# A change to a kernel

A Trainium2 kernel in raw Bass. Each change is traced through the code before it is run; then its result is given, and at the end why.

## The kernel

This version passes the check below. Parts that the changes do not touch are left out, as marked.

~~~python
from contextlib import ExitStack
import numpy as np
import concourse.bass as bass
import concourse.mybir as mybir
from concourse.alu_op_type import AluOpType as ALU
F32 = mybir.dt.float32
F32R = mybir.dt.float32r
I32 = mybir.dt.int32
ACT = mybir.ActivationFunctionType
AX = mybir.AxisListType
P = 128
NB = 2
T = 512
HID = 512
KX = HID // P
NC = T // P
LN_EPS = 1e-5
H, HP, G = 128, 64, 8
# ... lines 19 to 26 left out
NH, NKV, HD = 16, 4, 64
LAT = NH * HD
MQ = LAT // P
MK = NKV * HD // P
RING = 3
RAW = 6
# ... lines 33 to 48 left out
TAPS = 3
VT = T // 2
V_COLS = 2 * 4 * VT
# ... lines 52 to 54 left out
def place_memory(nc, ctx, A):
    m = Names()
    m.A = A
    m.step_decay = nc.dram_tensor("step_decay", (TILES, 2 * T), F32, kind="Internal").ap()
    m.mixed = nc.dram_tensor("mixed", (N_C2 // 2, P, 512), F32, kind="Internal").ap()
    m.chunk_decay = nc.dram_tensor("chunk_decay", (TILES, 2 * LATER), F32, kind="Internal").ap()
    def sb(name, shape, dt=F32, scope=ctx):
        return scope.enter_context(nc.sbuf_tensor(name, shape, dt))
# ... lines 63 to 79 left out
    m.xn = sb("xn", [P, KX, T])
    m.std = sb("std", [P, T])
    m.rstd = sb("rstd", [P, T])
    with ExitStack() as scope:
        m.CT = sb("CT", [P, G, T], scope=scope)
        m.Btok = sb("Btok", [P, G, NC, P], scope=scope)
        m.GT = sb("GT", [P, G, NC, P], scope=scope)
        m.dtt = sb("dtt", [P, NC, H], scope=scope)
        m.yacc = sb("yacc", [P, 2, T], scope=scope)
# ... lines 89 to 94 stand in the diff
        m.gate = sb("gate", [P, 2, T], scope=scope)
        m.Xk = sb("Xk", [P, NC, 2, HP], scope=scope)
# ... lines 97 to 99 left out
        with ExitStack() as inner:
            m.dtx = sb("dtx", [P, 11, T], scope=inner)
            m.adt_tok = sb("adt_tok", [P, NC - 1, H], scope=inner)
            m.BT = sb("BT", [P, G, T], scope=inner)
            m.jp = sb("jp", [P, PJ, TILES], scope=inner)
            m.bcp = sb("bcp", [P, 2 * G, 5], scope=inner)
            m.ea = sb("ea", [P, 1], scope=inner)
            m.dtw = sb("dtw", [P, KX, H], scope=inner)
            m.dtb = sb("dtb", [P, 1], scope=inner)
            m.alog = sb("alog", [P, 1], scope=inner)
        with ExitStack() as inner:
            m.Mm = sb("Mm", [P, 2, 2, T], scope=inner)
            m.Ce = sb("Ce", [P, 2, 2, LATER], scope=inner)
# ... lines 113 to 119 stand in the diff
        m.kph = sb("kph", [P, MK, T + 2], F32R, scope)
        m.kpl = sb("kpl", [P, MK, T + 2], F32R, scope)
# ... lines 122 to 127 left out
        m.att_b = sb("att_b", [P, 2 * (MQ + MK)], scope=scope)
# ... lines 129 to 132 left out
        m.kf = sb("kf", [P, MK, T], scope=scope)
        m.rq = sb("rq", [P, MQ, NC, 2], scope=scope)
        m.k_mean = sb("k_mean", [P, T], scope=scope)
# ... lines 136 to 143 stand in the diff
            m.qb, m.qsq = m.qb_qsq[:, 0:2, :], m.qb_qsq[:, 2:4, :]
            m.q1 = m.qb_qsq[:, :, :].rearrange("p (i two) t -> p i (two t)", two=2)
            m.nn = sb("nn", [P, T], scope=inner)
            m.rn = sb("rn", [P, T], scope=inner)
            m.ta = sb("ta", [P, T], scope=inner)
        with ExitStack() as inner:
            m.oh = sb("oh", [P, MQ, T], F32R, inner)
            m.ol = sb("ol", [P, MQ, T], F32R, inner)
            m.Pm = sb("Pm", [P, 4, 2, T], scope=inner)
            m.PT = sb("PT", [P, 2, 2, T], scope=inner)
            m.row_max = sb("row_max", [P, 4, 2], scope=inner)
            m.nmax = sb("nmax", [P, 4, 2], scope=inner)
            m.p_sum = sb("p_sum", [P, 4, 2], scope=inner)
# ... lines 157 to 173 left out
def place_semaphores(nc, ctx):
    s = Names()
    def sem(name):
        return ctx.enter_context(nc.semaphore(name))
# ... lines 178 to 188 left out
    s.ln_xn = sem("ln_xn")
# ... lines 190 to 197 left out
    s.tap = sem("tap")
    s.conv_ready = sem("conv_ready")
    s.bt_mm = sem("bt_mm")
    s.bt_copied = sem("bt_copied")
    s.g_mm = sem("g_mm")
    s.g_masked = sem("g_masked")
# ... lines 204 to 212 left out
    s.st_back = sem("st_back")
# ... lines 214 to 238 left out
    s.v_pool = sem("v_pool")
    s.v_hi = sem("v_hi")
# ... lines 241 to 247 stand in the diff
    s.qsq_ready = sem("qsq_ready")
    s.nm_mm = sem("nm_mm")
# ... lines 250 to 289 left out
    s.at_one = [s.xt_mm, s.x_ready, s.xd_ready, s.m_ready, s.st_mm, s.s_ready,
                s.y_mm, s.yd_ready, s.y_ready, s.y_acc, s.y_lo, s.y_sq, s.y_hi, s.gate_ready, s.scanned, s.ce_ready,
                s.ms_mm, s.sd_ready, s.rec_ready, s.out_scaled, s.ff_hh,
# ... lines 293 to 298 stand in the diff
    return s
def number(eng, i):
    return i if isinstance(i, int) else eng.snap(i)
def split3(pe, out, hi, lo, xhi, xlo, first, last):
    pe.matmul(out, hi, xlo, start=first, stop=False)
    pe.matmul(out, lo, xhi, start=False, stop=False)
# ... lines 305 to 334 left out
def source(m, n):
    if n in LATE_OUT:
        return m.A["wf"][LATE_OUT[n]]
    return m.A["wi0"][EARLY[n] if n in EARLY else n - BASE_FFN0] if ternary(n) else m.A["wf"][n]
# ... lines 339 to 342 left out
def up_tile(kind, f):
    if kind == 0 and f < 2:
        return (N_MAMBA - 1, N_MAMBA + 3)[f]
# ... lines 346 to 351 stand in the diff
    elif n >= RAW:
        sp.wait_ge(s.lo_ready, at.los + (lo_number(n - RAW) + RAW + 1))
    elif at.tiles and exact(n + N_ALL - RAW):
        sp.wait_ge(s.hi_ready, at.tiles + (n - RAW + 1))
    elif at.tiles:
        sp.wait_ge(s.lo_ready, at.los + (lo_number(n + N_ALL - RAW) - N_LO + RAW + 1))
    raw = m.raw[:, n % RAW, :]
    if ternary(n) or int4(n):
        raw = raw.bitcast(I32)
    sp.dma_start(raw, src).then_inc(s.w_loaded[n % RAW], 16)
def make_hi(act, m, s, at, n):
    act.wait_ge(s.w_used, at.tiles + (n + 1))
    if int4(n) and not down_tile(n):
        act.wait_ge(s.w_scaled, at.scaled + (scaled_number(n) + 1))
        src = m.w_f[:, n % RING, :]
    else:
        act.wait_ge(s.w_loaded[n % RAW], (at.rounds + (n // RAW + 1)) * 16)
        src = m.raw[:, n % RAW, :]
        if exact(n):
            src = src.bitcast(I32)
    act.activation(m.w_hi[:, n % RING, :], src, ACT.Copy).then_inc(s.hi_ready, 1)
def make_lo(pool, m, s, at, n):
    pool.wait_ge(s.hi_ready, at.tiles + (n + 1))
    src = m.w_f[:, n % RING, :] if int4(n) else m.raw[:, n % RAW, :]
    pool.tensor_tensor(m.w_lo[:, n % RING, :], src, m.w_hi[:, n % RING, :].bitcast(F32),
                       ALU.subtract).then_inc(s.lo_ready, 1)
def tile_split(pe, s, at, n):
    if exact(n):
        pe.wait_ge(s.hi_ready, at.tiles + (n + 1))
    else:
        pe.wait_ge(s.lo_ready, at.los + (lo_number(n) + RAW + 1))
def w_part(m, n, k):
    return m.w_hi[:, n % RING, k * P:(k + 1) * P], m.w_lo[:, n % RING, k * P:(k + 1) * P]
def project(pe, m, s, at, n, out, inputs=None):
    tile_split(pe, s, at, n)
    for k in range(KX):
        if inputs is not None:
            pe.wait_ge(s.ln_xl, inputs + (k + 1))
        hi, lo = w_part(m, n, k)
# ... lines 391 to 397 left out
def square(act, m, s, b, which, k):
    act.wait_ge(s.ln_xc, (b * 2 + which) * KX + (k + 1))
    act.activation(m.sq[:, k, :], m.xn[:, k, :], ACT.Square).then_inc(s.ln_sq, 1)
# ... lines 401 to 404 left out
def inverse_deviation(dve, m, s, b, which):
    dve.wait_ge(s.ln_sd, b * 2 + which + 1)
    dve.reciprocal(m.rstd[:, :], m.std[:, :]).then_inc(s.ln_rs, 1)
# ... lines 408 to 412 left out
def high_part(act, m, s, b, part, k):
    if part != 1:
        act.wait_ge(s.ln_xn, (b * 2 + part // 2) * KX + (k + 1))
    act.activation(m.xh[:, k, :], m.xn[:, k, :], ACT.Copy).then_inc(s.ln_xh, 1)
def low_part(dve, m, s, b, part, k):
    dve.wait_ge(s.ln_xh, (b * 3 + part) * KX + (k + 1))
    dve.tensor_tensor(m.xl[:, k, :], m.xn[:, k, :], m.xh[:, k, :].bitcast(F32), ALU.subtract).then_inc(s.ln_xl, 1)
def normalise(dve, m, s, b, part):
    dve.wait_ge(s.ln_rs, b * 2 + part // 2 + 1)
    for k in range(KX + 1):
        if k < KX:
            dve.tensor_tensor(m.xn[:, k, :], m.xn[:, k, :], m.rstd[:, :], ALU.mult).then_inc(s.ln_xn, 1)
        if k:
            low_part(dve, m, s, b, part, k - 1)
# ... lines 427 to 469 left out
def conv_dve(dve, s, bank, params, dst, i):
    dve.wait_ge(s.first_tap, i + 1)
    for k in range(3):
# ... lines 473 to 475 left out
        ins = dve.scalar_tensor_tensor(dst[:, shift:T], bank[:, 0:T - shift], params[:, k:k + 1],
# ... lines 477 to 501 left out
    at = At(act, b)
# ... lines 503 to 535 left out
    at = At(pe, b)
# ... lines 537 to 566 left out
    at = At(act, b)
# ... lines 568 to 618 left out
def bc_dve(dve, m, s, b):
# ... lines 620 to 624 left out
    def dt_step(i):
        if i == 1:
            dve.wait_ge(s.dt_mm, b + 1)
            dve.wait_ge(s.bc_loaded, (b + 1) * 80)
            dve.tensor_scalar(z, m.ps[:, BC_DT, :], m.dtb[:, 0:1], None, ALU.add).then_inc(s.dt_dve, 1)
            dve.wait_ge(s.dt_dve, done + 1)
            dve.scalar_tensor_tensor(nab, z, -1.0, z, ALU.mult, ALU.min).then_inc(s.dt_dve, 1)
        if i == 6:
            dve.wait_ge(s.dt_pool, pooled + 6)
            dve.scalar_tensor_tensor(dt, z, 0.0, sp2, ALU.max, ALU.add).then_inc(s.dt_dve, 1)
            dve.wait_ge(s.dt_dve, done + 3)
            dve.wait_ge(s.dt_act, acted + 1)
            dve.tensor_scalar(adt, dt, m.ea[:, 0:1], -1.0, ALU.mult, ALU.mult).then_inc(s.dt_dve, 1)
        if i == 7:
            dve.wait_ge(s.dt_dve, done + 4)
            dve.tensor_tensor_scan(cs, m.in_chunk[:, :], adt, 0.0, ALU.mult, ALU.add).then_inc(s.dt_dve, 1)
# ... lines 641 to 651 left out
def bc_pool(pool, m, s, b):
    at = At(pool, b)
# ... lines 654 to 657 left out
    u, w, lw, rw, d, e, sp, sp2 = (m.dtx[:, i, :] for i in (2, 3, 4, 9, 5, 6, 6, 7))
    adt, ex, th, den, num, rd, q, near, eL = (m.dtx[:, i, :] for i in (1, 3, 2, 7, 6, 0, 6, 9, 10))
    def dt_step(i):
        if i == 3:
            pool.wait_ge(s.dt_act, acted + 2)
            pool.tensor_scalar(w, u, 1.0, None, ALU.add).then_inc(s.dt_pool, 1)
            pool.wait_ge(s.dt_pool, pooled + 1)
            pool.tensor_scalar(d, w, 1.0, None, ALU.subtract).then_inc(s.dt_pool, 1)
            pool.wait_ge(s.dt_pool, pooled + 2)
            pool.tensor_tensor(e, u, d, ALU.subtract).then_inc(s.dt_pool, 1)
            pool.wait_ge(s.dt_act, acted + 3)
            pool.tensor_scalar(rw, rw, 0.5, 0.5, ALU.mult, ALU.add).then_inc(s.dt_pool, 1)
        if i == 5:
            pool.wait_ge(s.dt_pool, pooled + 4)
            pool.wait_ge(s.dt_act, acted + 4)
            pool.tensor_tensor(sp, e, rw, ALU.mult).then_inc(s.dt_pool, 1)
            pool.wait_ge(s.dt_pool, pooled + 5)
            pool.tensor_tensor(sp2, sp, lw, ALU.add).then_inc(s.dt_pool, 1)
        if i == 8:
            pool.wait_ge(s.dt_act, acted + 6)
            pool.tensor_scalar(den, th, -1.0, 1.0, ALU.mult, ALU.add).then_inc(s.dt_pool, 1)
            pool.tensor_scalar(num, th, 1.0, None, ALU.add).then_inc(s.dt_pool, 1)
            pool.tensor_scalar(near, adt, -1.0, None, ALU.is_gt).then_inc(s.dt_pool, 1)
        if i == 10:
            pool.wait_ge(s.dt_pool, pooled + 9)
            pool.wait_ge(s.dt_dve, done + 6)
            pool.tensor_tensor(q, num, rd, ALU.mult).then_inc(s.dt_pool, 1)
            pool.wait_ge(s.dt_pool, pooled + 10)
            pool.tensor_tensor(q, q, ex, ALU.subtract).then_inc(s.dt_pool, 1)
            pool.wait_ge(s.dt_pool, pooled + 11)
            pool.tensor_tensor(q, q, near, ALU.mult).then_inc(s.dt_pool, 1)
            pool.wait_ge(s.dt_pool, pooled + 12)
# ... lines 690 to 698 stand in the diff
        self.at, self.w0, self.n0, self.first_row = base.at, base.w0, base.n0, base.first_row
        self.J, self.N, self.conv = base.J, base.N, base.conv
        self.half, self.quarter = base.half, base.quarter
        self.k = k
        self.first = isinstance(j, int) and j == 0
        self.last = isinstance(j, int) and j == LAST
        self.new = not self.last or k < 8
# ... lines 706 to 710 left out
class Base:
    def __init__(self, eng, b, j):
        whole = isinstance(j, int)
        self.at = At(eng, b) if whole else At(eng, b, j, N_J)
        self.w0 = j * N_J if whole else 0
# ... lines 716 to 718 left out
        self.half = number(eng, b * (TILES // 2) + j * (NT // 2))
        self.quarter = number(eng, b * (TILES // 4) + j * (NT // 4))
        self.n0 = j * NT if whole else number(eng, j * NT)
        self.first_row = 0 if whole else number(eng, j * N_J)
def hs_no(o):
    return o.w0 + (16 + 2 * o.k if o.first and o.k < 2 else 14 + 3 * o.k)
def gate_no(o):
# ... lines 726 to 746 stand in the diff
    for j in range(NJ):
        base = Base(eng, b, j)
        for k in range(0 if j == 0 else 2, 11 if j == LAST else 10):
            step(Step(eng, b, j, k, base))
def tile_param(m, o, which, tile):
    n = o.n0 + tile
    return m.jp[:, which, n:n + 1] if isinstance(n, int) else m.jp[:, which, bass.ds(n, 1)]
def head_param(table, o, tile, r):
    n = (o.n0 + tile) * 2 + r
    return table[:, n:n + 1] if isinstance(n, int) else table[:, bass.ds(n, 1)]
def scan_pe(pe, m, s, b):
# ... lines 758 to 765 left out
    def states(o, k):
        pe.wait_ge(s.xd_ready, o.N + (o.k + 1))
        if o.first and o.k == 1:
            pe.wait_ge(s.bt_copied, (b + 1) * G)
# ... lines 770 to 791 left out
    def out_tile(o, k, chunks):
        n, t = out_no(o), k % NT
        if 0 in chunks:
            tile_split(pe, s, o.at, n)
            pe.wait_ge(s.y_lo, o.N + o.k)
            if o.first and o.k == 2:
                pe.wait_ge(s.g_masked, (b + 1) * G)
        hi, lo = m.w_hi[:, n % RING, :], m.w_lo[:, n % RING, :]
# ... lines 800 to 856 left out
def scan_act(act, m, s, b):
    def tap(o, k):
# ... lines 859 to 868 left out
    def silu(o, k):
        act.wait_ge(s.tap, (o.conv + (k + 1)) * 3)
        act.activation(m.hs[:, k % 2, :], m.hs[:, k % 2, :], ACT.Silu).then_inc(s.conv_ready, 1)
    def decay_x(o, k, c):
# ... lines 873 to 876 left out
        for r in range(2):
            ins = act.activation(m.Xd[:, c, r * HP:(r + 1) * HP], m.Xk[:, c, r, :], ACT.Copy,
                                 scale=head_param(m.to_end[:, c, :], o, k, r))
        if c == NC - 2:
            ins.then_inc(s.xd_ready, 1)
# ... lines 882 to 894 left out
    def step(o):
# ... lines 896 to 913 left out
        if o.new:
            if first_tile:
                b_copy(act, m, s, b, 7)
            make_hi(act, m, s, o.at, gate_no(o) + RING)
# ... lines 918 to 925 left out
        if o.last and i >= 8:
            for n in {8: (1, 2, 3), 9: (4, 5), 10: ()}[i]:
# ... lines 928 to 938 stand in the diff
        act.activation(m.sT[:, k, :], m.ps[:, OB + k, :], ACT.Copy)
def scan_dve(dve, m, s, b):
    def with_d(o, k):
        dve.wait_ge(s.y_mm, o.N + o.k)
        dve.scalar_tensor_tensor(m.ps[:, YB, :], m.hs[:, k % 2, :], tile_param(m, o, 5, k), m.ps[:, YB, :],
                                 ALU.mult, ALU.add).then_inc(s.yd_ready, 1)
    def gated(o, k):
        dve.wait_ge(s.yd_ready, o.N + o.k)
        dve.wait_ge(s.gate_ready, o.N + o.k)
        dve.tensor_tensor(m.ps[:, YB, :], m.ps[:, YB, :], m.gate[:, k % 2, :], ALU.mult).then_inc(s.y_ready, 1)
    def inputs(o, k):
# ... lines 950 to 952 left out
        dve.tensor_tensor(m.Xk[:, :, :, :], m.ps[:, GB, :].rearrange("p (c r d) -> p c r d", c=NC, r=2),
                          dt.unsqueeze(3).to_broadcast([P, NC, 2, HP]), ALU.mult).then_inc(s.x_ready, 1)
    def decays(o, k, r):
        if r == 0:
            dve.wait_ge(s.el_loaded[k % 2], (o.half + (k // 2 + 1)) * 16)
        dve.wait_ge(s.m_ready, o.N * 2 + (2 * k + r + 1))
        dve.tensor_tensor_scan(m.ps[:, LB, :], m.eL[:, k % 2, r * T:(r + 1) * T], m.ident4[:, :], 0.0,
                               ALU.mult, ALU.add).then_inc(s.scanned, 1)
    def decayed(o, k, r):
        dve.wait_ge(s.scanned, o.N * 2 + (2 * k + r + 2))
        if o.first and k < G and r == 0:
            dve.wait_ge(s.g_masked, b * G + (k + 1))
        dve.tensor_tensor(m.Mm[:, k % 2, r, :], m.ps[:, LB, :], m.GT[:, k % NT, :, :].rearrange("p c l -> p (c l)"),
                          ALU.mult).then_inc(s.m_ready, 1)
    def post(o, k):
        dve.wait_ge(s.y_hi, o.N + o.k)
        dve.scalar_tensor_tensor(m.yl[:, k % 2, :], m.ps[:, YB, :], tile_param(m, o, 6, k),
                                 m.yh[:, k % 2, :].bitcast(F32), ALU.mult, ALU.subtract).then_inc(s.y_lo, 1)
    def conv(o, k, tap):
# ... lines 972 to 974 left out
        else:
            dve.wait_ge(s.tap, i * 3 + tap)
        dve.scalar_tensor_tensor(m.hs[:, k % 2, 3 - tap:T], m.ps[:, HB, 0:T - (3 - tap)], tile_param(m, o, tap, k),
                                 m.hs[:, k % 2, 3 - tap:T], ALU.mult, ALU.add).then_inc(s.tap, 1)
    def carry(o, k):
        dve.wait_ge(s.st_mm, o.N + (o.k + 1))
        before = 3 * (o.k - 1) + 1
        dve.tensor_copy(m.Ss[:, 0, :], m.ps[:, YB, 0:P]).then_inc(s.s_ready, 1)
        dve.wait_ge(s.ec_loaded[k % 4], (o.quarter + (k // 4 + 1)) * 16)
        for c in (1, 2):
            dve.wait_ge(s.s_ready, o.N * 3 + (before + c))
            for r in range(2):
                cols = slice(r * HP, (r + 1) * HP)
                ins = dve.scalar_tensor_tensor(m.Ss[:, c, cols], m.Ss[:, c - 1, cols],
                                               m.eC[:, k % 4, r, c * P - 1:c * P],
                                               m.ps[:, YB, c * P + r * HP:c * P + (r + 1) * HP], ALU.mult, ALU.add)
            ins.then_inc(s.s_ready, 1)
# ... lines 992 to 994 left out
    def out_scaled(o, chunks):
# ... lines 996 to 1000 left out
        for c in chunks:
            dve.scalar_tensor_tensor(m.s_tok[:, c, :], m.ps[:, OB + c, :], m.r4[:, c:c + 1], m.s_tok[:, c, :],
                                     ALU.mult, ALU.add).then_inc(s.out_scaled, 1)
# ... lines 1004 to 1035 left out
    for k in range(1, KX, 2):
        dve.wait_ge(s.st_back, b * KX + (k + 1))
        dve.tensor_copy(m.sT[:, k, :], m.ps[:, OB + k, :])
def scan_pool(pool, m, s, b):
    def decayed_c(o, k):
# ... lines 1041 to 1045 left out
        pool.tensor_tensor(m.Ce[:, k % 2, :, :], m.CT[:, k % NT, P:T].unsqueeze(1).to_broadcast([P, 2, LATER]),
                           m.eC[:, k % 4, :, :], ALU.mult).then_inc(s.ce_ready, 1)
    def sum_squares(o, k):
        t = k % NT
        if t:
# ... lines 1051 to 1068 stand in the diff
            sum_squares(o, i - 2)
        if o.new:
# ... lines 1071 to 1076 left out
            make_lo(pool, m, s, o.at, out_no(o) + RING)
        if o.old and not o.last and i >= 8:
# ... lines 1079 to 1087 stand in the diff
        n = o.n0 + k
        row = m.step_decay[n:n + 1, :] if isinstance(n, int) else m.step_decay[bass.ds(n, 1), :]
# ... lines 1090 to 1092 left out
    def chunk_decay(o, k):
        n = o.n0 + k
        row = m.chunk_decay[n:n + 1, :] if isinstance(n, int) else m.chunk_decay[bass.ds(n, 1), :]
        if not (o.first and k < 4):
# ... lines 1097 to 1110 stand in the diff
    def step(o):
        i = o.k
        if o.new:
# ... lines 1114 to 1119 left out
        elif not o.first or i:
            for n in range(3):
# ... lines 1122 to 1130 stand in the diff
    return 0 if f == 0 else 2 + 3 * (f - 1)
class Stage:
    def __init__(self, eng, b, kind, i=0):
        self.at = At(eng, b, i, 6)
        self.b, self.kind = b, kind
# ... lines 1136 to 1146 left out
def ffn_times(pe, m, kind, n, out, k, xh, xl, first, last):
    hi, lo = w_part(m, n, k)
# ... lines 1149 to 1185 left out
        for which in range(2):
# ... lines 1187 to 1244 left out
def ffn_dve(dve, m, s, b, kind):
    def add_down(o, f):
        for k in range(KX):
# ... lines 1248 to 1252 left out
            if f == 0:
                ins = dve.tensor_scalar(m.fx[:, k, :], m.ps[:, FDN + k, :], scale, None, ALU.mult)
            else:
                dve.wait_ge(s.down_acc, o.d + ((f - 1) * KX + k + 1))
                ins = dve.scalar_tensor_tensor(m.fx[:, k, :], m.ps[:, FDN + k, :], scale, m.fx[:, k, :], ALU.mult, ALU.add)
            ins.then_inc(s.down_acc, 1)
    def stage(o, f, col):
# ... lines 1260 to 1269 left out
        dve.scalar_tensor_tensor(m.hf[:, f % 2, :], m.ps[:, FU + f % 2, :], column(m.fs, MF + col) if kind == 0 else 1.0,
                                 m.gs[:, f % 2, :], ALU.mult, ALU.mult).then_inc(s.ff_h, 1)
        dve.wait_ge(s.ff_hh, o.h + (f + 2))
        dve.tensor_tensor(m.hl[:, f % 2, :], m.hf[:, f % 2, :], m.hh[:, f % 2, :].bitcast(F32),
                          ALU.subtract).then_inc(s.ff_hl, 1)
# ... lines 1275 to 1286 left out
def residual(dve, m, s, b, kind, k):
    u = number(dve, (b * 2 + kind) * KX)
    x, mix, out = (m.fx, m.sT, m.sT) if kind == 0 else (m.sT, m.s2, m.xo)
    dve.wait_ge(s.fo_g, u + (k + 1))
    dve.tensor_tensor(m.gt[:, k, :], m.gg[:, k, :], mix[:, k, :], ALU.mult).then_inc(s.fo_gt, 1)
    dve.wait_ge(s.fo_gt, u + (k + 1))
    dve.tensor_tensor(out[:, k, :], m.gt[:, k, :], x[:, k, :], ALU.add).then_inc(s.fo_x, 1)
def ffn_pool(pool, m, s, b):
    kind = 1
# ... lines 1296 to 1305 left out
A_QKV = BASE_ATT
A_C1 = A_QKV + N_QKV
A_KC2 = A_C1 + N_C1
A_C2 = A_KC2 + N_KC2
A_WO = A_C2 + N_C2
PAD = TAPS - 1
# ... lines 1312 to 1318 left out
    return ap[:, i, k:k + T]
# ... lines 1320 to 1332 stand in the diff
    return flat[:, at:at + 4 * VT] if u is None else flat[:, at + u * VT:at + (u + 1) * VT]
# ... lines 1334 to 1341 left out
def att_pe(pe, m, s, b):
    at = At(pe, b)
    row = number(pe, b * NF)
    for i in range(N_QKV):
# ... lines 1346 to 1349 left out
        else:
            tile_split(pe, s, at, A_QKV)
            for k in range(KX):
                variance(pe, m, s, b, 1, k)
                pe.wait_ge(s.ln_xl, (b * 3 + 1) * KX + (k + 1))
                hi, lo = w_part(m, A_QKV, k)
# ... lines 1356 to 1366 left out
    for i in range(NF):
        if i < 2:
            pe.wait_ge(s.v_copied, b * 2 + 2)
        elif 4 <= i < 4 + MK:
            pe.wait_ge(s.c1_lo, b * MK + (i - 3))
        elif i >= 4 + MK:
            pe.wait_ge(s.q1_ready, b * MQ + (i - 3 - MK))
        xh, xl, t = (m.kph, m.kpl, i) if i < MK else (m.qph, m.qpl, i - MK)
        tile_split(pe, s, at, A_C1 + i)
        for k in range(TAPS):
            hi, lo = w_part(m, A_C1 + i, k)
# ... lines 1378 to 1384 left out
    def conv_q(t):
        for x in range(C2_PER):
            u, kh = divmod(x, 2)
# ... lines 1388 to 1390 left out
            for k in range(4):
# ... lines 1392 to 1394 left out
                hi, lo = w_part(m, n, k)
# ... lines 1396 to 1415 left out
    for t in range(MK):
        out = m.ps[:, B_CV + t, :]
        first_n = A_KC2 + 2 * t
        for x in range(MK * TAPS):
            if x % 4 == 0:
                tile_split(pe, s, at, first_n + x // 4)
            hi, lo = w_part(m, first_n + x // 4, x % 4)
# ... lines 1423 to 1432 left out
    first = number(pe, b * N_UNITS)
    pairs = number(pe, b * MQ)
    def scores(n):
# ... lines 1436 to 1440 left out
        for r in range(2):
            half = slice(r * HD, (r + 1) * HD)
# ... lines 1443 to 1475 left out
    for now, middle, late in in_units((0, 3, 4)):
# ... lines 1477 to 1488 left out
    for mt in range(KX):
        if mt == 2 and b + 1 < NB:
            variance0(pe, m, s, b + 1)
        if mt >= 2:
            pe.wait_ge(s.s2_copied, b * KX + (mt - 1))
        for half in range(2):
            n = A_WO + 2 * mt + half
            tile_split(pe, s, at, n)
            for k in range(4):
                t = 4 * half + k
                hi, lo = w_part(m, n, k)
                mm = split3(pe, m.ps[:, mt % 2, :], hi, lo, m.oh[:, t, :], m.ol[:, t, :], t == 0, t == MQ - 1)
            mm.then_inc(s.w_used, 1)
def att_prepare(act, m, s):
    for name, dst in (("cos", m.cos), ("sin", m.sin), ("rot", m.rot), ("blk", m.blk), ("causal", m.causal),
                      ("att_b", m.att_b), ("temp", m.temp)):
        act.dma_start(dst[:, :], m.A[name]).then_inc(s.att_loaded, 16)
def att_act(act, m, s, b):
    at = At(act, b)
    row = number(act, b * NF)
    for i in range(N_QKV):
# ... lines 1510 to 1513 left out
        elif i < NF:
# ... lines 1515 to 1517 left out
        make_hi(act, m, s, at, A_QKV + i + RING)
    act.wait_ge(s.att_loaded, (b + 1) * 16 * ATT_ARRAYS)
# ... lines 1520 to 1525 stand in the diff
        t = i - MK
# ... lines 1527 to 1535 left out
        make_hi(act, m, s, at, A_C1 + i + RING)
        if i < 2:
            act.wait_ge(s.mean_mm, b * 2 + (i + 1))
# ... lines 1539 to 1546 stand in the diff
        act.activation(m.vtok[:, :, v * P:(v + 1) * P], m.ps[:, B_V + v, :].rearrange("p (c d) -> p c d", c=NC),
                       ACT.Copy).then_inc(s.v_tok, 1)
# ... lines 1549 to 1551 left out
    def norm(count):
        act.wait_ge(s.nm_mm, count + 1)
        act.wait_ge(s.n_clamped, count + 1)
# ... lines 1555 to 1562 stand in the diff
        for k in range(C2_PER):
# ... lines 1564 to 1572 stand in the diff
    def exponentials(n):
        t, i = unit(n)
# ... lines 1575 to 1577 left out
        for r in range(2):
            ins = act.activation(m.Pm[:, n % 4, r, 0:(i + 1) * P], m.ps[:, B_S + 2 * (n % 2) + r, 0:(i + 1) * P], ACT.Exp,
                                 bias=m.nmax[:, n % 4, r:r + 1], scale=m.rq[:, t, i, r:r + 1], accum_out=m.p_sum[:, n % 4, r:r + 1])
        ins.then_inc(s.p_ready, 1)
# ... lines 1582 to 1591 left out
    for now, middle, late in in_units((0, 3, 5)):
# ... lines 1593 to 1602 left out
    for mt in range(KX):
        for half in range(2):
            if 2 * mt + half + RING < N_WO + RING:
                make_hi(act, m, s, at, A_WO + 2 * mt + half + RING)
        act.wait_ge(s.w_used, at.tiles + (A_WO + 2 * mt + 2 + RING))
        act.activation(m.s2[:, mt, :], m.ps[:, mt % 2, :], ACT.Copy).then_inc(s.s2_copied, 1)
# ... lines 1609 to 1612 left out
def att_dve(dve, m, s, b):
    row = number(dve, b * NF)
    at = At(dve, b)
    dve.wait_ge(s.ln_rs, b * 2 + 2)
    def scaled(i):
        dve.wait_ge(s.w_used, at.tiles + (A_QKV + i + 1 + RING))
        dve.tensor_tensor(m.ps[:, i % 4, :], m.ps[:, i % 4, :], m.rstd[:, :], ALU.mult).then_inc(s.qkv_scaled, 1)
    scaled(0)
    for i in range(N_QKV):
# ... lines 1622 to 1626 left out
        hi, lo, t = (m.qph, m.qpl, i) if i < MQ else (m.kph, m.kpl, i - MQ)
        dve.tensor_tensor(padded(lo, t, PAD), m.ps[:, i % 4, :], padded(hi, t, PAD).bitcast(F32),
                          ALU.subtract).then_inc(s.pre_lo, 1)
    for i in range(MK):
        dve.wait_ge(s.c1_hi, b * MK + (i + 1))
        dve.scalar_tensor_tensor(padded(m.k1l, i, PAD), m.ps[:, i % 4, :], m.att_b[:, MQ + i:MQ + i + 1],
                                 padded(m.k1h, i, PAD).bitcast(F32), ALU.add, ALU.subtract).then_inc(s.c1_lo, 1)
    def differences(t):
# ... lines 1635 to 1639 left out
        for u, x, y in ((0, even, next_even), (1, next_odd, odd), (3, next_even, odd)):
            ins = dve.tensor_tensor(v_full(m, t, u), x, y, ALU.subtract)
        ins.then_inc(s.v_dve, 1)
    def v_low(t):
        dve.wait_ge(s.v_hi, b * MQ + (t + 1))
        dve.tensor_tensor(v_all(m, t, 1), v_full(m, t), v_all(m, t, 0).bitcast(F32), ALU.subtract
# ... lines 1646 to 1651 left out
    def with_mean(count, parity, mean, bias, last_tile):
        dve.wait_ge(s.w_used, at.tiles + (last_tile + 1 + RING))
        if count - row >= 2:
# ... lines 1655 to 1660 stand in the diff
        dve.wait_ge(s.w_used, at.tiles + (A_C2 + C2_PER * t + C2_PER // 2 + RING))
        dve.wait_ge(s.qsq_ready, row + MK + t - 1)
        dve.scalar_tensor_tensor(halves(t), m.ps[:, c2_banks(t)[0], :].rearrange("p (two n) -> p two n", two=2),
                                 m.att_b[:, NF + MK + t:NF + MK + t + 1],
                                 m.k_mean[:, :].rearrange("p (n two) -> p two n", two=2), ALU.add, ALU.add).then_inc(s.half_out, 1)
    def inner_parts(t):
        sums, differences = (m.ps[:, bank, 0:VT] for bank in c2_banks(t)[1:])
        dve.wait_ge(s.w_used, at.tiles + (A_C2 + C2_PER * t + 6 + RING))
        dve.wait_ge(s.half_out, (b * MQ + t) * 2 + 1)
        dve.scalar_tensor_tensor(halves(t), sums.unsqueeze(1).to_broadcast([P, 2, VT]), 0.5, halves(t),
                                 ALU.mult, ALU.add).then_inc(s.half_out, 1)
# ... lines 1672 to 1676 left out
    def rotated(count, parity, dst):
        dve.wait_ge(s.qb_ready, count + 1)
        dve.wait_ge(s.q_final, count + 1)
        dve.tensor_tensor(m.ta[:, :], m.qb[:, parity, :], m.cos[:, :], ALU.mult).then_inc(s.t_cos, 1)
        dve.wait_ge(s.rot_mm, count + 1)
        dve.tensor_tensor(m.ps[:, B_ROT, :], m.ps[:, B_ROT, :], m.sin[:, :], ALU.mult).then_inc(s.t_sin, 1)
        dve.wait_ge(s.t_sin, count + 2)
        dve.tensor_tensor(dst, m.ps[:, B_ROT, :], m.ta[:, :], ALU.add).then_inc(s.t_sum, 1)
# ... lines 1685 to 1689 left out
    def final_k(count, parity, t):
        rotated(count, parity, m.ta[:, :])
        inverse_norm(count, T, m.rn[:, :]).then_inc(s.n_rec, 1)
        dve.wait_ge(s.n_rec, b * MK + (t + 1))
        dve.tensor_scalar(m.rn[:, :], m.rn[:, :], m.temp[:, 0:1], HD ** -0.5, ALU.mult, ALU.mult
                          ).then_inc(s.k_scaled, 1)
        dve.wait_ge(s.k_scaled, b * MK + (t + 1))
        dve.wait_ge(s.t_sum, count + 1)
        dve.tensor_tensor(m.kf[:, t, :], m.ta[:, :], m.rn[:, :], ALU.mult).then_inc(s.q_final, 1)
# ... lines 1699 to 1702 left out
    dve.wait_ge(s.att_loaded, (b + 1) * 16 * ATT_ARRAYS)
    dve.wait_ge(s.mean_copied, (b + 1) * 2)
# ... lines 1705 to 1718 stand in the diff
    pairs = number(dve, b * MQ)
    def maxima(n):
# ... lines 1721 to 1727 left out
        dve.tensor_tensor(m.nmax[:, n % 4, :], m.row_max[:, n % 4, :], m.rq[:, t, i, :], ALU.mult).then_inc(s.s_max, 1)
    def inverses(n):
        dve.wait_ge(s.p_ready, first + (n + 1))
        dve.reciprocal(m.rs[:, n % 4, :], m.p_sum[:, n % 4, :]).then_inc(s.sum_rec, 1)
        if unit(n)[1] == NC - 1:
            dve.wait_ge(s.sum_rec, first + (n + 1))
            for r in range(2):
                p = m.Pm[:, n % 4, r, :]
                ins = dve.tensor_scalar(p, p, m.rs[:, n % 4, r:r + 1], None, ALU.mult)
            ins.then_inc(s.wide_scaled, 1)
    def out_lo(t):
        dve.wait_ge(s.o_hi, pairs + (t + 1))
        dve.tensor_tensor(m.ol[:, t, :], m.ps[:, B_O + t % 2, :], m.oh[:, t, :].bitcast(F32),
                          ALU.subtract).then_inc(s.o_lo, 1)
    for now, middle, late in in_units((0, 1, 6)):
# ... lines 1743 to 1755 left out
def att_pool(pool, m, s, b):
    at = At(pool, b)
    pool.wait_ge(s.ln_mm, (b + 1) * 4)
    pool.sem_inc(s.pads_free, 1)
    pool.memset(m.qp[:, :, :, 0:PAD].bitcast(F32), 0.0).then_inc(s.pads_zeroed, 1)
    pool.memset(m.q1[:, :, 0:PAD], 0.0).then_inc(s.pads_zeroed, 1)
    for x in (m.kph, m.kpl, m.k1h, m.k1l):
        pool.memset(x[:, :, 0:PAD].bitcast(F32), 0.0).then_inc(s.pads_zeroed, 1)
# ... lines 1764 to 1769 stand in the diff
            if t >= 4:
                pool.wait_ge(s.v_lo, b * MQ + (t - 3))
            pool.tensor_tensor(v_full(m, t, 2), m.q1[:, t % 2, 1:1 + T:2], m.q1[:, t % 2, 2:2 + T:2],
                               ALU.add).then_inc(s.v_pool, 1)
# ... lines 1774 to 1777 left out
    first = number(pool, b * N_UNITS)
    def scale(n):
        i = unit(n)[1]
        pool.wait_ge(s.sum_rec, first + (n + 1))
        for r in range(2):
            p = m.Pm[:, n % 4, r, 0:(i + 1) * P]
            ins = pool.tensor_scalar(p, p, m.rs[:, n % 4, r:r + 1], None, ALU.mult)
        ins.then_inc(s.p_scaled, 1)
# ... lines 1786 to 1789 left out
        make_lo(pool, m, s, at, A_WO + k)
def att_loads(sp, m, s, b, at):
# ... lines 1792 to 1798 stand in the diff
        load_tile(sp, m, s, at, A_WO + k, m.A["wf"][WF_C2 + MQ * TAPS * 2 + k])
def sp_program(sp, m, s):
    for b in range(NB):
# ... lines 1802 to 1807 stand in the diff
        att_loads(sp, m, s, b, at)
        ffn_loads(sp, m, s, b, at, 1)
    sp.wait_ge(s.stored, NB * KX * 16 + 1)
def ffn_loads(sp, m, s, b, at, kind):
# ... lines 1812 to 1815 left out
            load_scales(sp, m, s, at, k)
# ... lines 1817 to 1822 stand in the diff
    if g >= QRING:
        sp.wait_ge(s.w_scaled, at.scaled + (g - QRING + 1))
    sp.dma_start(m.q_scale[:, g % QRING, :], m.A["q_scales"][g:g + 1, :].to_broadcast([P, 512])
                 ).then_inc(s.q_loaded[g % QRING], 16)
def program(nc, A):
    with ExitStack() as ctx:
        m = place_memory(nc, ctx, A)
        s = place_semaphores(nc, ctx)
        block = ctx.enter_context(nc.Block())
# ... lines 1832 to 1835 left out
        def _(pool):
            pool.drain().then_inc(s.lo_ready, RAW)
# ... lines 1838 to 1840 left out
            for b in range(NB):
                at = At(pool, b)
                for n in range(RING):
# ... lines 1844 to 1851 stand in the diff
        def _(act):
            for name, dst in (("ident4", m.ident4[:, :]), ("in_chunk", m.in_chunk[:, :]), ("mean_w", m.mean_w[:, :]), ("later", m.later[:, :]),
                              ("upto", m.upto[:, :]), ("eps", m.eps[:, :]), ("sel", m.staged[:, :, :])):
                act.dma_start(dst, A[name]).then_inc(s.const_loaded, 16)
            act.dma_start(m.fs[:, :], A["fs"]).then_inc(s.fs_loaded, 16)
# ... lines 1857 to 1919 left out
def k_tiles(w):
    mt, kh = w.shape[0] // P, w.shape[1] // 512
# ... lines 1922 to 1939 left out
    a["wf"] = np.concatenate([k_tiles(bc)[:, 0], mamba] + attention_tiles(g))
# ... lines 1941 to 1949 left out
    for kind, gate_w, up_w, down_w in ((0, "L0_ffn_gate_t", "L0_ffn_up_t", "L0_ffn_down_t"),
                                       (1, "L1_ffn_gate_q", "L1_ffn_up_q", "L1_ffn_down_q")):
# ... lines 1952 to 1967 left out
def matrices(w):
    mt, kt = w.shape[0] // P, w.shape[1] // P
# ... lines 1970 to 2002 left out
def kernel(**inputs):
# ... lines 2004 to 2007 left out
    A = {k: nc.dram_tensor(f"in_{k}", v.shape, mybir.dt.from_np(v.dtype), kind="ExternalInput").ap()
         for k, v in arrays.items()}
    A["out"] = nc.dram_tensor("out_x", (NB, P, KX, T), F32, kind="ExternalOutput").ap()
# ... lines 2011 to 2014 left out
~~~

## The check

Each version is built for the chip and then run in the instruction-level simulator with its race detector on. The run must end, and the outputs must be finite and agree with the reference within bounds. A version can fail by a data race, a semaphore race, a deadlock, NaN or inf, wrong values, a read of memory that it has not written, or a refusal by the build. The simulator fills memory that was never written with NaN and refuses most reads of bytes that still belong to an earlier tile.

## Change 1, to the kernel above

~~~diff
--- before.py
+++ after.py
@@ -89,6 +89,8 @@
         m.s_tok = sb("s_tok", [P, NC, HID], scope=scope)
         m.sd4 = sb("sd4", [P, NC], scope=scope)
         m.r4 = sb("r4", [P, NC], scope=scope)
+        with ExitStack() as early:
+            m.taps_early = sb("taps_early", [P, 2, TAPS, 512], scope=early)
         m.eL = sb("eL", [P, 2, 2 * T], scope=scope)
         m.eC = sb("eC", [P, 4, 2, LATER], scope=scope)
         m.hs = sb("hs", [P, 2, T], scope=scope)
@@ -113,7 +115,6 @@
             m.yh = sb("yh", [P, 2, T], F32R, scope=inner)
             m.yl = sb("yl", [P, 2, T], F32R, scope=inner)
             m.ysq = sb("ysq", [P, 2, T], scope=inner)
-            m.taps = sb("taps", [P, 2, TAPS, 512], scope=inner)
     sb2 = ctx.enter_context(ExitStack())
     m.s2 = sb("s2", [P, KX, T], scope=sb2)
     with ExitStack() as scope:
@@ -136,8 +137,11 @@
         with ExitStack() as inner:
             m.qp = sb("qp", [P, MQ, 2, T + 2], F32R, inner)
             m.qph, m.qpl = m.qp[:, :, 0, :], m.qp[:, :, 1, :]
-            m.v_first = sb("v_first", [P, MQ // 2 * V_COLS], F32R, inner)
-            m.v_second = m.qp[:, :, :, :].rearrange("p i h t -> p (i h t)")
+            m.v_0 = sb("v_0", [P, 2 * V_COLS], F32R, inner)
+            with ExitStack() as late:
+                m.taps_late = sb("taps_late", [P, 2, TAPS, 512], scope=late)
+            m.v_2 = sb("v_2", [P, 2 * V_COLS], F32R, inner)
+            m.v_4 = m.qp[:, :, :, :].rearrange("p i h t -> p (i h t)")
             m.k1h = sb("k1h", [P, MK, T + 2], F32R, inner)
             m.k1l = sb("k1l", [P, MK, T + 2], F32R, inner)
             m.qb_qsq = sb("qb_qsq", [P, 4, T], scope=inner)
@@ -241,7 +245,6 @@
     s.v_lo = sem("v_lo")
     s.half_out = sem("half_out")
     s.mixed_ready = sem("mixed_ready")
-    s.mixed_stored = sem("mixed_stored")
     s.c1_hi = sem("c1_hi")
     s.c1_lo = sem("c1_lo")
     s.qb_ready = sem("qb_ready")
@@ -293,6 +296,7 @@
                 s.n_ready, s.n_clamped, s.t_sin, s.q_final, s.tr_mm, s.pv_mm, s.o_lo, s.stored]
     s.el_loaded = [ctx.enter_context(nc.semaphore(f"el_loaded{i}")) for i in range(2)]
     s.ec_loaded = [ctx.enter_context(nc.semaphore(f"ec_loaded{i}")) for i in range(4)]
+    s.mixed_stored = [ctx.enter_context(nc.semaphore(f"mixed_stored{i}")) for i in range(2)]
     s.taps_loaded = [ctx.enter_context(nc.semaphore(f"taps_loaded{i}")) for i in range(2)]
     s.q_loaded = [ctx.enter_context(nc.semaphore(f"q_loaded{i}")) for i in range(QRING)]
     s.w_loaded = [ctx.enter_context(nc.semaphore(f"w_loaded{i}")) for i in range(RAW)]
@@ -346,6 +350,47 @@
     return gate_tile(kind, f) + 1
 def int4(n):
     return n >= BASE_FFN1
+N_MIX = 16
+MIX_EARLY = 5
+def mix_buffer(m, job):
+    return (m.taps_early if job < MIX_EARLY else m.taps_late)[:, job % 2, :, :]
+def mix_load(sp, m, s, job):
+    if job >= 2:
+        sp.wait_ge(s.mixed_stored[job % 2], job // 2 * 32)
+    if job == MIX_EARLY:
+        sp.wait_ge(s.st_back, KX)
+    mt, kh = divmod(job, 2)
+    for tap in range(TAPS):
+        sp.dma_start(mix_buffer(m, job)[:, tap, :], m.A["wf"][WF_C2 + mt * 6 + tap * 2 + kh]).then_inc(s.taps_loaded[job % 2], 16)
+def mix_store(sp, m, s, job):
+    mt, kh = divmod(job, 2)
+    sp.wait_ge(s.mixed_ready, (job + 1) * TAPS)
+    sp.dma_start(m.mixed[mt * 4 + kh], mix_buffer(m, job)[:, 2, :]).then_inc(s.mixed_stored[job % 2], 16)
+    sp.dma_start(m.mixed[mt * 4 + 2 + kh], mix_buffer(m, job)[:, 1, :]).then_inc(s.mixed_stored[job % 2], 16)
+def mix_next(sp, m, s, job):
+    mix_store(sp, m, s, job)
+    if 1 <= job and job + 1 not in (MIX_EARLY, MIX_EARLY + 1, N_MIX):
+        mix_load(sp, m, s, job + 1)
+def mix(pool, m, s, job, part):
+    g = mix_buffer(m, job)
+    if part == 0:
+        pool.wait_ge(s.taps_loaded[job % 2], (job // 2 + 1) * TAPS * 16)
+        ins = pool.tensor_tensor(g[:, 0, :], g[:, 0, :], g[:, 2, :], ALU.add)
+    elif part == 1:
+        pool.wait_ge(s.mixed_ready, job * TAPS + 1)
+        ins = pool.tensor_tensor(g[:, 2, :], g[:, 0, :], g[:, 1, :], ALU.add)
+    else:
+        pool.wait_ge(s.mixed_ready, job * TAPS + 2)
+        ins = pool.tensor_tensor(g[:, 1, :], g[:, 0, :], g[:, 1, :], ALU.subtract)
+    ins.then_inc(s.mixed_ready, 1)
+def mix_all(pool, m, s, b, jobs):
+    for job in jobs if b == 0 else ():
+        for part in range(TAPS):
+            mix(pool, m, s, job, part)
+MIX_IN_BC = {8: (0, 1), 12: (2,), 17: (3,), 21: (4,)}
+MIX_IN_FFN = {9: 5, 15: 6, 21: 7, 27: 8, 33: 9, 39: 10}
+MIX_IN_QKV = {1: 11, 3: 12, 5: 13, 7: 14, 9: 15}
+MIX_AT = {i: (job, part) for job, at in ((2, (0, 1, 2)), (3, (6, 7, 9)), (4, (13, 14, 15))) for part, i in enumerate(at)}
 def load_tile(sp, m, s, at, n, src):
     if n >= RAW and exact(n - RAW):
         sp.wait_ge(s.hi_ready, at.tiles + (n - RAW + 1))
@@ -690,9 +735,12 @@
             pool.tensor_tensor(eL, ex, q, ALU.add).then_inc(s.dt_pool, 1)
             pool.wait_ge(s.dt_pool, pooled + 13)
             pool.memset(eL.rearrange("p (c l) -> p c l", c=NC)[:, :, 0:1], 0.0).then_inc(s.dt_pool, 1)
+    mix_all(pool, m, s, b, range(2))
     for i in range(N_BC):
         make_lo(pool, m, s, at, i + RING)
         dt_step(i)
+        if b == 0 and i in MIX_AT:
+            mix(pool, m, s, *MIX_AT[i])
 LAST = NJ - 1
 class Step:
     def __init__(self, eng, b, j, k, base):
@@ -726,21 +774,13 @@
     return hs_no(o) + 1
 def out_no(o):
     return o.w0 + (24 + 2 * o.k if o.last and o.k >= 8 else 16 + 3 * o.k)
-N_MIX = MQ * 2
 WF_C2 = N_MAMBA + N_QKV + N_C1 + N_KC2
-def mixed_no(job, part):
-    mt, kh = divmod(job, 2)
-    return mt * 4 + part * 2 + kh
 def c2_source(m, k):
     mt, r = divmod(k, C2_PER)
     u, kh = divmod(r, 2)
     if u < 2:
         return m.A["wf"][WF_C2 + mt * 6 + (0, 2)[u] * 2 + kh]
     return m.mixed[mt * 4 + (u - 2) * 2 + kh]
-def mix_at(b, o, behind):
-    if b or not o.new or not (0 <= o.n0 + o.k - behind < TAPS * N_MIX):
-        return None
-    return divmod(o.n0 + o.k - behind, TAPS)
 def ms_bank(o):
     return YB if o.last else GB
 def scan_steps(eng, b, step):
@@ -928,11 +968,6 @@
                 make_hi(act, m, s, o.at, BASE_FFN0 + n)
         elif o.old:
             make_hi(act, m, s, o.at, out_no(o) + RING)
-        job = mix_at(b, o, 10)
-        if job and job[1] == 0:
-            act.wait_ge(s.mixed_ready, (job[0] + 1) * TAPS)
-            for part, place in ((0, 2), (1, 1)):
-                act.dma_start(m.mixed[mixed_no(job[0], part)], m.taps[:, job[0] % 2, place, :]).then_inc(s.mixed_stored, 16)
     scan_steps(act, b, step)
     for k in range(0, KX, 2):
         act.wait_ge(s.st_back, b * KX + (k + 1))
@@ -1051,18 +1086,6 @@
             pool.wait_ge(s.y_sq, o.N + o.k)
             pool.wait_ge(s.y_acc, o.J * (NT - 1) + t)
             pool.tensor_tensor(m.yacc[:, o.J % 2, :], m.yacc[:, o.J % 2, :], m.ysq[:, t % 2, :], ALU.add).then_inc(s.y_acc, 1)
-    def mix(job, part):
-        g = m.taps[:, job % 2, :, :]
-        if part == 0:
-            pool.wait_ge(s.taps_loaded[job % 2], (job // 2 + 1) * TAPS * 16)
-            ins = pool.tensor_tensor(g[:, 0, :], g[:, 0, :], g[:, 2, :], ALU.add)
-        elif part == 1:
-            pool.wait_ge(s.mixed_ready, job * TAPS + 1)
-            ins = pool.tensor_tensor(g[:, 2, :], g[:, 0, :], g[:, 1, :], ALU.add)
-        else:
-            pool.wait_ge(s.mixed_ready, job * TAPS + 2)
-            ins = pool.tensor_tensor(g[:, 1, :], g[:, 0, :], g[:, 1, :], ALU.subtract)
-        ins.then_inc(s.mixed_ready, 1)
     def step(o):
         i = o.k
         if o.old:
@@ -1079,9 +1102,6 @@
             make_lo(pool, m, s, o.at, out_no(o) + RING)
         if o.last and i == 8:
             make_lo(pool, m, s, o.at, BASE_FFN0 + 2)
-        job = mix_at(b, o, 7)
-        if job:
-            mix(*job)
     scan_steps(pool, b, step)
 def scan_loads(sp, m, s, b):
     def step_decay(o, k):
@@ -1097,14 +1117,6 @@
             sp.wait_ge(s.y_mm, o.N + (k - 2))
         sp.dma_start(m.eC[:, k % 4, :, :].rearrange("p r l -> p (r l)"), row.to_broadcast([P, 2 * LATER])
                      ).then_inc(s.ec_loaded[k % 4], 16)
-    def taps(job, tap):
-        if tap == 0 and job < 2:
-            sp.wait_ge(s.g_masked, (b + 1) * G)
-            sp.wait_ge(s.bt_copied, (b + 1) * G)
-        elif tap == 0:
-            sp.wait_ge(s.mixed_stored, (job - 1) * 32)
-        mt, kh = divmod(job, 2)
-        sp.dma_start(m.taps[:, job % 2, tap, :], m.A["wf"][WF_C2 + mt * 6 + tap * 2 + kh]).then_inc(s.taps_loaded[job % 2], 16)
     def weights(o, n):
         if n >= FIRST:
             load_tile(sp, m, s, o.at, n, source(m, n))
@@ -1122,9 +1134,6 @@
                 weights(o, o.w0 + (17 + 3 * i + n))
         if not (o.last and i >= 7):
             chunk_decay(o, i + 1)
-        job = mix_at(b, o, 4)
-        if job:
-            taps(*job)
     scan_steps(sp, b, step)
 FG, FU, FDN = 0, 2, 4
 def first_tile(f):
@@ -1320,13 +1329,11 @@
 def one(ap, i):
     return ap[:, i, :] if isinstance(i, int) else ap[:, bass.ds(i, 1), :].rearrange("p o t -> p (o t)")
 def v_part(m, t, u, lo=0):
-    half = m.v_first if t < MQ // 2 else m.v_second
-    at = t % (MQ // 2) * V_COLS + lo * 4 * VT + u * VT
-    return half[:, at:at + VT]
+    return v_all(m, t, lo)[:, u * VT:(u + 1) * VT]
 def v_all(m, t, lo):
-    half = m.v_first if t < MQ // 2 else m.v_second
-    at = t % (MQ // 2) * V_COLS + lo * 4 * VT
-    return half[:, at:at + 4 * VT]
+    whole, first = (m.v_0, 0) if t < 2 else (m.v_2, 2) if t < 4 else (m.v_4, 4)
+    at = (t - first) * V_COLS + lo * 4 * VT
+    return whole[:, at:at + 4 * VT]
 def v_full(m, t, u=None):
     flat = m.qf[:, :, :].rearrange("p i t -> p (i t)")
     at = t % 4 * 4 * VT
@@ -1520,6 +1527,9 @@
     def v_high(t):
         act.wait_ge(s.v_dve, b * MQ + (t + 1))
         act.wait_ge(s.v_pool, b * MQ + (t + 1))
+        if t == 2:
+            for i in range(2):
+                act.wait_ge(s.mixed_stored[i], N_MIX // 2 * 32)
         act.activation(v_all(m, t, 0), v_full(m, t), ACT.Copy).then_inc(s.v_hi, 1)
     for i in range(N_C1):
         act.wait_ge(s.w_used, at.tiles + (A_C1 + i + 1 + RING))
@@ -1539,8 +1549,9 @@
             act.activation((m.nn, m.k_mean)[i][:, :], m.ps[:, (B_QMEAN, B_KMEAN)[i], :], ACT.Copy).then_inc(s.mean_copied, 1)
         if t >= 2:
             v_high(t - 2)
-    for t in (MQ - 2, MQ - 1):
-        v_high(t)
+    for t in range(MK):
+        make_hi(act, m, s, at, A_KC2 + t + RING)
+        v_high(MQ - MK + t)
     act.activation(m.causal_r[:, :], m.causal[:, :], ACT.Copy).then_inc(s.mask_ready, 1)
     for v in range(2):
         act.wait_ge(s.vt_mm, b * 2 + (v + 1))
@@ -1555,8 +1566,9 @@
         cols = T if count - row < MK else 2 * NC
         act.activation(m.nn[:, 0:cols], m.ps[:, B_NM, 0:cols], ACT.Sqrt).then_inc(s.n_ready, 1)
     for t in range(MK):
-        for k in range(2):
-            make_hi(act, m, s, at, A_KC2 + 2 * t + k + RING)
+        if t:
+            for k in range(2):
+                make_hi(act, m, s, at, A_KC2 + 2 * t + k + RING)
         squares(row + t, t)
     norm(row)
     for t in range(MQ):
@@ -1564,9 +1576,8 @@
             make_hi(act, m, s, at, A_C2 + C2_PER * t + k + RING)
             if k == 3:
                 norm(row + MK + t - 1)
-                if t == 0:
-                    for kx in range(KX):
-                        high_part(act, m, s, b, 2, kx)
+                if 1 <= t <= KX:
+                    high_part(act, m, s, b, 2, t - 1)
         squares(row + MK + t, t % 2)
     norm(row + (NF - 1))
     first = number(act, b * N_UNITS)
@@ -1655,6 +1666,8 @@
             dve.wait_ge(s.qsq_ready, count - 1)
         dve.scalar_tensor_tensor(m.qb[:, parity, :], m.ps[:, B_CV + parity, :], m.att_b[:, NF + bias:NF + bias + 1], mean[:, :],
                                  ALU.add, ALU.add).then_inc(s.qb_ready, 1)
+    def scaled_input(k):
+        dve.tensor_tensor(m.xn[:, k, :], m.xn[:, k, :], m.rstd[:, :], ALU.mult).then_inc(s.ln_xn, 1)
     def halves(t):
         return m.qb[:, t % 2, :].rearrange("p (n two) -> p two n", two=2)
     def outer_parts(t):
@@ -1705,14 +1718,17 @@
     for t in range(MK):
         with_mean(row + t, t, m.nn, t, A_KC2 + 2 * t + 1)
     final_k(row, 0, 0)
-    normalise(dve, m, s, b, 2)
     outer_parts(0)
     final_k(row + 1, 1, 1)
     inner_parts(0)
     for t in range(MQ):
         if t + 1 < MQ:
             outer_parts(t + 1)
+        if t < KX:
+            scaled_input(t)
         final_q(row + MK + t, t % 2, t)
+        if t < KX:
+            low_part(dve, m, s, b, 2, t)
         if t + 1 < MQ:
             inner_parts(t + 1)
     first = number(dve, b * N_UNITS)
@@ -1764,6 +1780,8 @@
     pool.memset(m.vT[:, :, 0:1], 0.0).then_inc(s.pads_zeroed, 1)
     for k in range(RING, N_QKV + N_C1 + N_KC2):
         make_lo(pool, m, s, at, A_QKV + k)
+        if k in (4, 6, 8):
+            mix_all(pool, m, s, b, (11 + k // 2,))
         t = k - N_QKV - MK - RING
         if 0 <= t < MQ:
             pool.wait_ge(s.q1_ready, b * MQ + (t + 1))
@@ -1792,7 +1810,10 @@
     before_c2 = N_QKV + N_C1 + N_KC2
     for k in range(before_c2):
         load_tile(sp, m, s, at, A_QKV + k, m.A["wf"][N_MAMBA + k])
-    sp.wait_ge(s.mixed_stored, N_MIX * 32)
+        if b == 0 and k in MIX_IN_QKV:
+            mix_next(sp, m, s, MIX_IN_QKV[k])
+    for i in range(2):
+        sp.wait_ge(s.mixed_stored[i], N_MIX // 2 * 32)
     for k in range(N_C2):
         load_tile(sp, m, s, at, A_C2 + k, c2_source(m, k))
     for k in range(N_WO):
@@ -1802,6 +1823,13 @@
         at = At(sp, b)
         for n in range(FIRST):
             load_tile(sp, m, s, at, n, m.A["wf"][n])
+            if b == 0 and n == RAW - 1:
+                for job in range(2):
+                    mix_load(sp, m, s, job)
+            for job in MIX_IN_BC.get(n, ()) if b == 0 else ():
+                mix_next(sp, m, s, job)
+        for i in range(2):
+            sp.wait_ge(s.mixed_stored[i], (MIX_EARLY + 1 - i) // 2 * 32)
         sp.wait_ge(s.decay_stored, (b + 1) * 32)
         scan_loads(sp, m, s, b)
         ffn_loads(sp, m, s, b, at, 0)
@@ -1817,6 +1845,11 @@
     for k in range(N_FFN):
         n = base + k
         load_tile(sp, m, s, at, n, m.A["wi1"][k] if kind else source(m, n))
+        if kind == 0 and b == 0 and k == 3:
+            for job in (MIX_EARLY, MIX_EARLY + 1):
+                mix_load(sp, m, s, job)
+        if kind == 0 and b == 0 and k in MIX_IN_FFN:
+            mix_next(sp, m, s, MIX_IN_FFN[k])
         if kind == 1 and k >= QRING and not down_tile(n) and scaled_number(n) >= QRING:
             load_scales(sp, m, s, at, scaled_number(n))
 def load_scales(sp, m, s, at, g):
@@ -1844,8 +1877,10 @@
                     make_lo(pool, m, s, at, n)
                 bc_pool(pool, m, s, b)
                 scan_pool(pool, m, s, b)
+                mix_all(pool, m, s, b, range(MIX_EARLY, 12))
                 for k in range(RING):
                     make_lo(pool, m, s, at, A_QKV + k)
+                mix_all(pool, m, s, b, (12,))
                 att_pool(pool, m, s, b)
                 ffn_pool(pool, m, s, b)
         @block.scalar
~~~

### Trace

1. Hunks, in order.
   - `taps_early` [P,2,3,512] is placed and released before `eL`, and `m.taps` goes.
   - `taps_late` is placed and released before `v_2`. V storage is split into `v_0`, `v_2` and `v_4`.
   - `mixed_stored` becomes two semaphores.
   - New `mix_*` helpers and the tables `MIX_IN_BC`, `MIX_IN_FFN`, `MIX_IN_QKV` and `MIX_AT`.
   - `bc_pool` mixes jobs 0 to 4. The scan loses its mixing on ACT, Pool and SP.
   - `v_part` and `v_all` are re-indexed, and `v_high` gains a wait at t == 2.
   - Two `make_hi` calls move earlier. `high_part`, `scaled_input` and `low_part` of part 2 are spread over t.
   - `att_loads`, `sp_program` and `ffn_loads` gain loads, stores and waits. Pool's program mixes 5..11, then 12.

2. Early bytes. `taps_early` is 2*3*512*4 = 12288 bytes. `eL` takes 8192 of them and `eC` the next 4096. Does an `eL` or `eC` load overtake a mix store? Before `scan_loads`, SP waits `mixed_stored[i]` for `(MIX_EARLY + 1 - i) // 2 * 32`. That is 96 for slot 0 (jobs 0, 2, 4) and 64 for slot 1 (jobs 1, 3). Those are full counts, so this closes.

3. Counts. Job 2 loads after `mixed_stored[0]` >= 32, both stores of job 0. Pool waits `taps_loaded[0]` >= 96 for job 2, and nothing of job 4 is in flight until the stores of job 2 give 64. The Trainium skill's DMA page warns that two DMAs sharing a semaphore can meet a partial count. Here every wait takes the total of all that has been issued, so no semaphore race. Parts 1 and 2 on Pool wait `mixed_ready` 3*job+1 and 3*job+2, which orders the read and rewrite of `g`.

4. BC interleave. SP loads tiles 0..5, jobs 0 and 1, then tiles 6..8, which need lo of 0..2, made before `bc_pool`. `mix_next(0)` and `mix_next(1)` need `mixed_ready` 3 and 6, reached by `mix_all(range(2))`.
   - Job 2 is mixed at i = 0, 1, 2. Its load was issued at n = 8 and its store is at n = 12.
   - Job 3 is loaded at 12, mixed at i = 6, 7, 9 and stored at 17. Pool at i = 9 needs tile 12, already loaded.
   - Job 4 is loaded at 17, mixed at i = 13..15 (lo of tiles 16..18) and stored at 21. The value of `FIRST` is left out. The filter `n >= FIRST` with step 1 loading 20, 21, 22 agrees with n = 21 being reached. No cycle here.

5. Late bytes. `taps_late` (12288 bytes) lies within `v_2` (2*2048*4 = 16384). Job 5 waits `s.st_back` >= 4, so PE has read the scan's buffers. ACT's `v_high(2)` waits both `mixed_stored` at 256, and DVE's `v_low` follows `v_hi`. Whether FFN buffers share these bytes rests on left-out lines.

6. Where does SP stand while it waits for `st_back`? In `ffn_loads` the loop loads `n = base + k`, and at `k == 3` calls `mix_load` for job 5, which does `sp.wait_ge(s.st_back, KX)`. SP's queue holds tile k = 4 and all later ones behind that wait. Which tiles does the scan itself need? With w0 removed, the last group has `hs_no` = 14+3k, its gate one above and `out_no` = 16+3k, giving 35, 36, 37 at k = 7. For k = 8, 9 `out_no` is 24+2k = 40 and 42. `up_tile` names `N_MAMBA - 1` and `N_MAMBA + 3`. With 64 tiles, N_MAMBA is 16+3*64 = 208, which is 40 in these relative numbers. So the late out tiles are k = 0 and k = 2 of the FFN loop and are loaded before the wait. PE's own weights for the scan are present.

7. ACT needs more. At step 7 it makes hi for `out_no + RING` = 40. In the last group it runs `for n in {8: (1, 2, 3), 9: (4, 5), 10: ()}[i]:` with `make_hi(act, m, s, o.at, BASE_FFN0 + n)`. Step 8 makes 41, 42, 43, which agrees with BASE_FFN0 = 40. Step 9 makes 44 and 45. `make_hi` waits `s.w_loaded[n % RAW]` for the round of tile n. Tile 44 is k = 4 of SP's loop, behind the `st_back` wait.

8. Could `scan_loads` have loaded 44 already? Its `17 + 3 * i + n` runs would reach 44 at i = 9, but the FFN loop loads from `base + 0`, and `wi1[k]` shows base is the first tile of the kind. Loading 40 twice would break the ring counts, so the scan's loads should stop at 39. The branch that stops them is left out, as is the assignment of `base`.

9. Does `st_back` depend on ACT work after that `make_hi`? `st_back` comes from PE moving `s_tok` back, after `out_scaled` of the last group. That needs `r4`, hence `sd_ready`, the deviation of the summed squares. Pool adds the last tile's square with `sum_squares(o, i - 2)`, t = 7 at i = 9. The mean matmul and ACT's root come after it. Non-last groups end at k = 9 and finish in the next group's k = 2, so the last group has k = 10 for this. ACT's queue is strict FIFO (the Trainium skill's TensorE page), so step 10 cannot pass step 9's `make_hi(44)`.

10. The ring of waits: SP waits `st_back` 4; PE waits `out_scaled`; DVE waits the root; ACT is held at `w_loaded` of tile 44; that load is behind SP's wait. At b = 0 this holds on every schedule. The old code had no SP wait there, and its taps waits concerned `g_masked`, `bt_copied` and `mixed_stored`, all met during the scan.

11. The rest. In QKV, `mix_next(11)` at k = 1 needs job 11, mixed by Pool in `range(MIX_EARLY, 12)` before any lo of QKV. Job 12 is loaded then and mixed after lo of tile 2. Jobs 13, 14, 15 follow at Pool's k = 4, 6, 8 and SP stores them at 5, 7, 9. Spread norm: DVE's `low_part(t)` waits ACT's `high_part(t)` at iteration t+1, right after `norm(row + MK + t)`, which `final_q(t)` needs as well. `ln_xn` is raised by `scaled_input(t)` ahead of it. Both close.

12. Weighing: storage, counts and the other interleaves close. The `k == 3` position leaves tiles 44 and 45 unloaded while ACT needs them before the step that lets `st_back` rise. Only the left-out placement of the root and the end of the scan's loads could undo this. The forecast is a hang in the first batch, at the turn from scan to FFN 0.

Verdict before the run: it deadlocks (chance of passing: 24 in 100).

### Result

The version passed the check. It also gave the right result on a Trainium2 chip.

## Why change 1 passed

A near version failed with a semaphore race:

~~~text
SemaphoreRace: SP (I-77) waits for semaphore $166 mixed_stored >= 32, which can be met by SP (I-71) (incremented it to 16), SP (I-72) (incremented it to 32) and also by SP (I-74) (incremented it to 48), SP (I-75) (incremented it to 64): on hardware the wait may pass after either.
~~~

From that version to this one (the hunks that bear on the fault; 3 others are left out):

~~~diff
--- before.py
+++ after.py
@@ -246,5 +246,4 @@
     s.half_out = sem("half_out")
     s.mixed_ready = sem("mixed_ready")
-    s.mixed_stored = sem("mixed_stored")
     s.c1_hi = sem("c1_hi")
     s.c1_lo = sem("c1_lo")
@@ -298,4 +297,5 @@
     s.el_loaded = [ctx.enter_context(nc.semaphore(f"el_loaded{i}")) for i in range(2)]
     s.ec_loaded = [ctx.enter_context(nc.semaphore(f"ec_loaded{i}")) for i in range(4)]
+    s.mixed_stored = [ctx.enter_context(nc.semaphore(f"mixed_stored{i}")) for i in range(2)]
     s.taps_loaded = [ctx.enter_context(nc.semaphore(f"taps_loaded{i}")) for i in range(2)]
     s.q_loaded = [ctx.enter_context(nc.semaphore(f"q_loaded{i}")) for i in range(QRING)]
@@ -357,5 +357,5 @@
 def mix_load(sp, m, s, job):
     if job >= 2:
-        sp.wait_ge(s.mixed_stored, (job - 1) * 32)
+        sp.wait_ge(s.mixed_stored[job % 2], job // 2 * 32)
     if job == MIX_EARLY:
         sp.wait_ge(s.st_back, KX)
@@ -366,6 +366,6 @@
     mt, kh = divmod(job, 2)
     sp.wait_ge(s.mixed_ready, (job + 1) * TAPS)
-    sp.dma_start(m.mixed[mt * 4 + kh], mix_buffer(m, job)[:, 2, :]).then_inc(s.mixed_stored, 16)
-    sp.dma_start(m.mixed[mt * 4 + 2 + kh], mix_buffer(m, job)[:, 1, :]).then_inc(s.mixed_stored, 16)
+    sp.dma_start(m.mixed[mt * 4 + kh], mix_buffer(m, job)[:, 2, :]).then_inc(s.mixed_stored[job % 2], 16)
+    sp.dma_start(m.mixed[mt * 4 + 2 + kh], mix_buffer(m, job)[:, 1, :]).then_inc(s.mixed_stored[job % 2], 16)
 def mix_next(sp, m, s, job):
     mix_store(sp, m, s, job)
~~~

The likeliest break was reuse of a mixing buffer. At `MIX_IN_BC[8] = (0, 1)`, SP issues both stores of job 0, then both of job 1, then `mix_load` for job 2, which overwrites job 0's buffer.

In the near version that load waited for one `mixed_stored` at `(job - 1) * 32` = 32, with 64 already issued. The message names this: I-77 waits for 32, which I-71 and I-72 can meet, but also I-74 and I-75. From the order of the code, these are likely the stores of jobs 0 and 1. The Trainium skill's DMA page gives the rule: DMAs finish independently, so early completions of one can fill the count meant for another.

Now the stores raise `s.mixed_stored[job % 2]`, and the load waits `job // 2 * 32`. For job 2 that is slot 0 at 32, exactly job 0's two stores; job 4 waits 64, job 5 waits slot 1 at 64, job 6 waits slot 0 at 96. Each is the full slot total then issued. The final waits take 8 * 32 = 256 per slot. The scan's 96 and 64 are totals in batch 0; in batch 1, SP has already waited for 256. The run met no deadlock.

The trace in hindsight. The chain of steps 6 to 10 went wrong in its conclusion, though single readings in it, such as SP's queue standing behind the wait, are right. It built a hang from `if kind == 0 and b == 0 and k == 3:` and `sp.wait_ge(s.st_back, KX)`, with ACT held at `make_hi` of tile 44.

Three links were assumed: step 8 took `base` for FFN 0 from `wi1[k]`, which is indexed by k only for kind 1; it had the scan's loads stop at 39 because they "should"; and step 9 put ACT's root after step 9's `make_hi` calls. No printed line fixes any of them, and the pass shows that the combination does not occur; which link is false is not shown. The printed code supported a question there, yet step 10 claimed a hang "on every schedule".

Step 3 closed the real risk by a sufficient rule, but its "every wait takes the total of all that has been issued" is too wide: in batch 1 the scan waits for 96 and 64 after 256 were issued per slot. That is harmless: SP issues the later stores of each slot only after `mix_load` has waited for 96 or 64 there, so the increments that these waits do not count are ordered after those that they count. The printed table `MIX_IN_BC`, run by hand, would have shown job 1's stores preceding job 2's load, and so why a wait for 32 on one shared semaphore is not enough.

To carry over. When DMA stores from alternating buffers guard reuse by a semaphore count, list which stores are already issued at each wait and check that the count is their full total on that semaphore, or that every increment it leaves out is ordered after those it counts. A predicted cycle needs every link in a quoted line before it is called certain.
